# A change to a kernel

A Trainium2 kernel in raw Bass. Each change is traced through the code before it is run; then its result is given, and at the end why.

## The inputs

From the reference program:

~~~python
kernel_name = 'mk_conv_preact_d1_conv_nchw256_3b7cc1'
_drawn_inputs = setup_inputs
def setup_inputs(seed: int = 0):
    np.random.seed(seed)
    _w = jnp.asarray
    def _rec_inputs():
        import jax
        import jax.numpy as jnp
        _gk = jax.random.key(seed)
        x = -0.0003957 + 1 * jax.random.normal(jax.random.fold_in(_gk, 1), (16, 256, 56, 56), jnp.float32)
        return x
    x = _rec_inputs()
    def _L0_conv_setup():
        import jax, jax.numpy as jnp
        import numpy as np
        from jax import lax
        EPS = 0.0001
        K, STRIDE, PAD = (3, 1, 1)
        def _conv_nchw(x, w, stride, pad):
            return lax.conv_general_dilated(x, w, window_strides=(stride, stride), padding=[(pad, pad), (pad, pad)], dimension_numbers=('NCHW', 'OIHW', 'NCHW'))
        key = jax.random.key(seed)
        ks = jax.random.split(key, 6)
        N, C, H, W = (16, 256, 56, 56)
        Cout = 256
        return {'x': jax.random.normal(ks[0], (N, C, H, W), jnp.float32), 'bn_gamma': jax.random.uniform(ks[1], (C,), jnp.float32, 0.5, 1.5), 'bn_beta': jax.random.normal(ks[2], (C,), jnp.float32) * 0.1, 'conv_w': jax.random.normal(ks[3], (Cout, C, K, K), jnp.float32) * (1.0 / np.sqrt(C * K * K)), 'conv_b': jax.random.normal(ks[4], (Cout,), jnp.float32) * 0.01, 'beta_conv_b': jax.random.normal(ks[5], (1,), jnp.float32) * 0.01}
    _L0_conv_all = _L0_conv_setup()
    _L0_conv_in = {k: v for k, v in _L0_conv_all.items() if k in ('bn_gamma', 'bn_beta', 'conv_w', 'conv_b', 'beta_conv_b', )}
    del _L0_conv_all
    return {
        "x": x,
        "L0_conv_bn_gamma": _L0_conv_in["bn_gamma"],
        "L0_conv_bn_beta": _L0_conv_in["bn_beta"],
        "L0_conv_conv_w": _L0_conv_in["conv_w"],
        "L0_conv_conv_b": _L0_conv_in["conv_b"],
        "L0_conv_beta_conv_b": _L0_conv_in["beta_conv_b"],
    }
def setup_inputs(seed=0):
    import zlib
    import numpy as np
    out = dict(_drawn_inputs(seed))
    spreads = {}
    factors = {'L0_conv_conv_b': 8.0}
    for name, (base, spread) in spreads.items():
        noise = np.random.default_rng([zlib.crc32(name.encode()), seed]).standard_normal(out[name].shape)
        drawn = base * np.exp(spread * noise) if base else spread * noise
        out[name] = jnp.asarray(drawn.astype(out[name].dtype))
    for name, factor in factors.items():
        out[name] = (out[name] * factor).astype(out[name].dtype)
    return out
~~~

## The kernel

This version passes the check below. Parts that the changes do not touch are left out, as marked.

~~~python
from contextlib import ExitStack
import concourse.bass as bass
from concourse import mybir
F32 = mybir.dt.float32
F16 = mybir.dt.float16
U32 = mybir.dt.uint32
ALU = mybir.AluOpType
ACT = mybir.ActivationFunctionType
AX = mybir.AxisListType
P = 128
NI, C, H, W = 16, 256, 56, 56
CT = C // P
HR = H // 2
HPX = HR * W
J = W // 4
N = HR * J
K6 = 6
G4 = 2 * CT
UP = 60
GROUP = 8
GN_EPS, BN_EPS = 1e-5, 1e-4
SROWS = 7
SN = SROWS * W
SCH = HPX // SN
VPLANE = {0: 0, 5: 1, 1: 2, 2: 3, 3: 4, 4: 5}
BANKS = (1, 3, 2, 4, 0, 5)
C_GROUP, C_SEL, C_TRI, C_COUNT = 0, P, P + 15, P + 15 + P
C_WIDTH = C_COUNT + W
def conv_preact(nc, x, w_t, gamma, beta, conv_b, beta_b, consts, map_rows, out):
    x_v = x.rearrange("n (c p) (h r) w -> n c h p (r w)", p=P, h=2)
    out_v = out.rearrange("n (c p) (h r) w -> n c h p (r w)", p=P, h=2)
    x_pairs = x_v[1:NI - 1].rearrange("(i k) c h p f -> i k c h p f", k=2)
    w_v = w_t.rearrange("(c p) t o -> p c (t o)", p=P)
    with ExitStack() as ctx:
        def sb(name, shape, dt=F32):
            return ctx.enter_context(nc.sbuf_tensor(name, shape, dt))
        def sem(name):
            return ctx.enter_context(nc.semaphore(name))
        xb = sb("xb", [P, 2, G4, HPX])
        U = sb("U", [P, CT, 2, K6, 3, C], F16)
        V = sb("V", [P, 2, CT, K6, (H + 2) * J], F16)
        u = sb("u", [P, HR, UP], F16)
        T = sb("T", [P, K6, N], F16)
        T4 = sb("T4", [P, 4, N], F16)
        cq = sb("cq", [P, 4, N], F16)
        aq = sb("aq", [P, 2, N], F16)
        r = sb("r", [P, CT, HPX])
        ssum = sb("ssum", [P, HPX])
        shi = sb("shi", [P, HPX], F16)
# ... lines 50 to 64 left out
        mxb = sb("mxb", [P, C])
        scl = sb("scl", [P, C])
        inv_s = sb("inv_s", [P, CT])
        neg_inv = sb("neg_inv", [P, CT])
        st = sb("st", [P, 2, CT, 8, 6])
# ... lines 70 to 74 left out
        AB = sb("AB", [P, NI, 2, CT])
        eps = sb("eps", [P, 2])
        ab = sb("ab", [P, 2, 2, CT])
        scratch = V[:, :, :, :, :].rearrange("p a c k n -> p (a c k n)").bitcast(F32)
        wt = scratch[:, 0:CT * 9 * C].rearrange("p (c a b o) -> p c a b o", c=CT, a=3, b=3)
        wtmp = scratch[:, CT * 9 * C:CT * 9 * C + 6 * 3 * C].rearrange("p (k a o) -> p k a o", k=6, a=3)
        acc = ctx.enter_context(nc.psum_tensor("acc", [P, K6, 512], F32))
        csum = ctx.enter_context(nc.psum_tensor("csum", [P, 512], F32))
        box = ctx.enter_context(nc.psum_tensor("box", [P, 512], F32))
        w_in, vec_in, cst_in = sem("w_in"), sem("vec_in"), sem("cst_in")
        x_in = [[sem(f"x_in{a}{g}") for g in range(G4)] for a in range(2)]
        x_out = [[sem(f"x_out{a}{g}") for g in range(G4)] for a in range(2)]
        stats_read, aggr_done, mv_done = sem("stats_read"), sem("aggr_done"), sem("mv_done")
        wmax, wall, wrow, wscale = sem("wmax"), sem("wall"), sem("wrow"), sem("wscale")
        w_pool, w_act, scale_ready = sem("w_pool"), sem("w_act"), sem("scale_ready")
        step, dev_ready, grp = sem("step"), sem("dev_ready"), sem("grp")
        var_ready, root_out, coef_ready = (
            sem(s) for s in ("var_ready", "root_out", "coef_ready"))
        pads, weights_ready = sem("pads"), sem("weights_ready")
        ab_ready, u_ready, t_ready, t4_ready, cq_done, aq_done, v_ready = (
            sem(s) for s in ("ab_ready", "u_ready", "t_ready", "t4_ready", "cq_done", "aq_done", "v_ready"))
        hi_ready, lo_ready = sem("hi_ready"), sem("lo_ready")
        abs_done, q_ready, s_ready, cs_done, cs8_ready, crow_in = (
            sem(s) for s in ("abs_done", "q_ready", "s_ready", "cs_done", "cs8_ready", "crow_in"))
        hpart, hsum_ready, box_done, bm_ready, bm_stored = (
            sem(s) for s in ("hpart", "hsum_ready", "box_done", "bm_ready", "bm_stored"))
        bmap_in = [sem(f"bmap_in{h}") for h in range(2)]
        m13_done, m24_done, m05_done, ev13, sd_done, y05_done, y_done, scaled, added = (
            sem(s) for s in ("m13_done", "m24_done", "m05_done", "ev13", "sd_done", "y05_done",
                             "y_done", "scaled", "added"))
        WA = 12
        WP = 15
        STAT_LOADS = 16 * (NI // 2)
        def arrived(n, parity):
            return STAT_LOADS + 8 * (n - parity)
        def at_least(eng, s, value):
            if not (isinstance(value, int) and value <= 0):
                eng.wait_ge(s, value)
        def columns_of_u(first, step, count):
            return u[:, :, first:first + 4 * J].rearrange(
                "p r (j q) -> p q r j", q=4)[:, 0:(count - 1) * step + 1:step]
        def planes(t):
            return t.rearrange("p q (r j) -> p q r j", j=J)
        block = ctx.enter_context(nc.Block())
        @block.sync
        def _(sp):
            def stat_loads(i, even):
                for o, a in enumerate((1, 0)):
                    for g in range(G4):
                        if not isinstance(i, int):
                            sp.wait_ge(stats_read, 8 * i - 8 + G4 * o + g + 1)
                        sp.dma_start(xb[:, a, g, :], x_v[even + a, g % 2, g // 2])\
                          .then_inc(x_in[a][g], 16)
            stat_loads(0, NI - 2)
            with sp.Fori(1, NI // 2) as i:
                stat_loads(i, i * -2 + (NI - 2))
            def crow_load(m):
                sp.wait_ge(cs8_ready, m + 1)
                at_least(sp, hsum_ready, m)
                for k in range(2 * SCH):
                    sp.dma_start(crow[SROWS * k:SROWS * (k + 1), 1:W + 1],
                                 cs8[k:k + 1, :].rearrange("a (r w) -> a r w", w=W)).then_inc(crow_in, 16)
            def store(n, a, g):
                sp.wait_ge(added, 4 * n + g + 1)
                sp.dma_start(out_v[n, g % 2, g // 2], xb[:, a, g, :]).then_inc(x_out[a][g], 16)
            def load(n, a, g, pair, ahead):
                src = x_v[n] if pair is None else x_pairs[pair + ahead // 2, ahead % 2]
                sp.wait_ge(x_out[a][g], 8 * (n - a))
                sp.dma_start(xb[:, a, g, :], src[g % 2, g // 2]).then_inc(x_in[a][g], 16)
            def image(n, a, loads, last_loads, prep, first=False, pair=None):
                sp.wait_ge(bm_ready, n + 1)
                sp.dma_start(map_rows[n].rearrange("(h i r j) -> h r i j", h=2, i=4, r=HR)[0],
                             bm[0:HR]).then_inc(bm_stored, 16)
                sp.dma_start(map_rows[n].rearrange("(h i r j) -> h r i j", h=2, i=4, r=HR)[1],
                             bm[HR:H]).then_inc(bm_stored, 16)
                sp.wait_ge(bm_stored, 32 * n + 32)
                for h in range(2):
                    if not first:
                        sp.wait_ge(scaled, 4 * n - 2 + 2 * h)
                    sp.dma_start(bmap[:, h, :],
                                 map_rows[bass.ds(n, 1), h * HPX:(h + 1) * HPX].to_broadcast([P, HPX]))\
                      .then_inc(bmap_in[h], 16)
                if not first:
                    store(n - 1, 1 - a, 3)
                    if last_loads:
                        load(n + 1, 1 - a, 3, pair, 2 - a)
                for g in range(3):
                    if prep and g == 2:
                        crow_load(n + 1)
                    store(n, a, g)
                    if loads:
                        load(n + 2, a, g, pair, 3 - a)
# ... lines 167 to 179 left out
        def _(pool):
            done = [0]
            def after_own():
                pool.wait_ge(w_pool, done[0])
            def signal(ins):
                ins.then_inc(w_pool, 1)
                done[0] += 1
# ... lines 187 to 212 left out
            for a in range(2):
                for ci in range(CT):
                    for e in (0, (H + 1) * J):
                        last = nc.gpsimd.memset(V[:, a, ci, :, e:e + J], 0.0)
                        last.then_inc(weights_ready, 1)
            def add_x(n, a, g):
                pool.wait_ge(scaled, 4 * n + g + 1)
                xv = xb[:, a, g, :].rearrange("p (r j i) -> p r j i", j=J, i=4)
                yv = y[:, g % 2].rearrange("p i (r j) -> p r j i", j=J)
                nc.gpsimd.tensor_tensor(xv, xv, yv, ALU.add).then_inc(added, 1)
            def sum_rest(m, h):
                pool.wait_ge(hi_ready, 2 * m + h + 1)
                nc.gpsimd.tensor_tensor(slo[:, :], ssum[:, :], shi[:, :], ALU.subtract).then_inc(lo_ready, 1)
            def image(n, a, prep=True, first=False):
                if not first:
                    add_x(n - 1, 1 - a, 3)
                add_x(n, a, 0)
                if prep:
                    sum_rest(n + 1, 0)
                add_x(n, a, 1)
                if prep:
                    sum_rest(n + 1, 1)
                add_x(n, a, 2)
            for g in range(G4):
                pool.wait_ge(u_ready, g + 1)
                if g:
                    pool.wait_ge(cq_done, g)
                nc.gpsimd.tensor_scalar(planes(T4[:, :]), columns_of_u(0, 1, 4), 0.0, 8.0, ALU.max, ALU.mult)\
                  .then_inc(t4_ready, 1)
            sum_rest(0, 0)
            sum_rest(0, 1)
            image(0, 0, first=True)
# ... lines 245 to 248 left out
            add_x(NI - 1, 1, 3)
        @block.scalar
        def _(act):
            for c in range(CT):
                act.dma_start(wt[:, c], w_v[:, c].rearrange("p (a b o) -> p a b o", a=3, b=3)).then_inc(w_in, 16)
            act.dma_start(cst[:, :], consts).then_inc(cst_in, 16)
            for k, v in enumerate((gamma, beta, conv_b)):
                act.dma_start(vec[:, k, :], v).then_inc(vec_in, 16)
            act.dma_start(bb[:, :], beta_b.to_broadcast([P, 1])).then_inc(vec_in, 16)
            for ci in range(CT):
                w0, w1, w2 = (wt[:, ci, :, d, :] for d in range(3))
# ... lines 260 to 280 left out
            def coefficients(m, a):
                src = AB[:, m:m + 1] if isinstance(m, int) else AB[:, bass.ds(m, 1)]
                nc.scalar.activation(ab[:, a:a + 1], src, ACT.Copy).then_inc(ab_ready, 1)
                act.wait_ge(ab_ready, m + 1)
            def signs(m, a, g, with_t4=True):
                s = 4 * m + g
                c = g % 2
                act.wait_ge(x_in[a][g], arrived(m, a))
                at_least(act, t_ready, 2 * s)
                at_least(act, t4_ready, s)
                nc.scalar.activation(u[:, :, 1:W + 1], xb[:, a, g, :].rearrange("p (r w) -> p r w", w=W),
                                     ACT.Sign, scale=ab[:, a, 0, c:c + 1], bias=ab[:, a, 1, c:c + 1])\
                  .then_inc(u_ready, 1)
                at_least(act, cq_done, s)
                at_least(act, aq_done, s)
                act.wait_ge(u_ready, s + 1)
                nc.scalar.activation(planes(T[:, 0:4]), columns_of_u(2, 1, 4), ACT.Relu, scale=2.0)\
                  .then_inc(t_ready, 1)
                if with_t4:
                    nc.scalar.activation(planes(T4[:, :]), columns_of_u(0, 1, 4), ACT.Relu, scale=8.0)\
                      .then_inc(t4_ready, 1)
                nc.scalar.activation(planes(T[:, 4:6]), columns_of_u(1, 2, 2), ACT.Relu, scale=4.0)\
                  .then_inc(t_ready, 1)
            def absolute(m, a, g):
                c, h = g % 2, g // 2
                act.wait_ge(x_in[a][g], arrived(m, a))
                at_least(act, s_ready, 2 * m + h)
                nc.scalar.activation(r[:, c, :], xb[:, a, g, :], ACT.Abs, scale=ab[:, a, 0, c:c + 1],
                                     bias=ab[:, a, 1, c:c + 1]).then_inc(abs_done, 1)
                if c == 1:
                    act.wait_ge(abs_done, 4 * m + g + 1)
                    nc.scalar.activation(r[:, c, :], r[:, c, :], ACT.Relu, scale=-1.0, bias=1.0)\
                      .then_inc(q_ready, 1)
            def sum_high(m, h):
                act.wait_ge(s_ready, 2 * m + h + 1)
                at_least(act, cs_done, 2 * m + h)
                nc.scalar.activation(shi[:, :], ssum[:, :], ACT.Copy).then_inc(hi_ready, 1)
            def channel_sums(m):
                act.wait_ge(cs_done, 2 * m + 2)
                at_least(act, crow_in, 128 * m)
                nc.scalar.activation(cs8[:, :], csum[0:2 * SCH, 0:SN], ACT.Copy, bias=float(P))\
                  .then_inc(cs8_ready, 1)
            def evacuate(n, g):
                act.wait_ge(m13_done, 4 * n + g + 1)
                at_least(act, sd_done, 2 * (4 * n + g))
                nc.scalar.activation(m13[:, :, :], acc[:, 0:2, 0:N], ACT.Copy,
                                     scale=inv_s[:, g % 2:g % 2 + 1]).then_inc(ev13, 1)
            act.wait_ge(coef_ready, 1)
            act.wait_ge(pads, 5)
            coefficients(0, 0)
            for g in range(G4):
                signs(0, 0, g, with_t4=False)
            for g in range(3):
                absolute(0, 0, g)
            sum_high(0, 0)
            absolute(0, 0, 3)
            def image(n, a, prep=True, first=False):
                if first:
                    act.wait_ge(scale_ready, 2)
                    evacuate(0, 0)
                    sum_high(0, 1)
                if prep:
                    coefficients(n + 1, 1 - a)
                for g in range(G4):
                    if prep and g == 3:
                        sum_high(n + 1, 1)
                    if prep:
                        signs(n + 1, 1 - a, g)
                    if first and g == 0:
                        channel_sums(0)
                    else:
                        evacuate(n, g)
                    if prep and g == 1:
                        sum_high(n + 1, 0)
                    if prep:
                        for k in ((0, 1), (2,), (3,), ())[g]:
                            absolute(n + 1, 1 - a, k)
                        if g == 3:
                            channel_sums(n + 1)
            image(0, 0, first=True)
            with act.Fori(0, (NI - 2) // 2) as i:
# ... lines 362 to 365 left out
        def _(pe):
# ... lines 367 to 381 left out
            def sums(m, h):
                pe.wait_ge(hi_ready, 2 * m + h + 1)
                pe.wait_ge(lo_ready, 2 * m + h + 1)
                if h == 0:
                    at_least(pe, cs8_ready, m)
                    if isinstance(m, int) and m == 0:
                        pe.wait_ge(coef_ready, 1)
                for k in range(SCH):
                    j = SCH * h + k
                    for part in (shi, slo):
                        last = nc.tensor.matmul(
                            csum[0:2 * SCH, 0:SN], sel[:, 7 - j:15 - j], part[:, k * SN:(k + 1) * SN],
                            start=(j == 0 and part is shi), stop=(j == 2 * SCH - 1 and part is slo))
                last.then_inc(cs_done, 1)
            def boxed(n):
                pe.wait_ge(hsum_ready, n + 1)
                at_least(pe, bm_ready, n)
                nc.tensor.matmul(box[:, 0:W], cst[0:H, C_TRI:C_TRI + P], hsum[:, 1, :],
                                 start=True, stop=True).then_inc(box_done, 1)
            def products(n, a, g, pair):
                h, co = g // 2, g % 2
                free, count = ((ev13, 1), (sd_done, 2), (y05_done, 1))[pair]
                at_least(pe, free, count * (4 * n + g))
                for b in (2 * pair, 2 * pair + 1):
                    k = BANKS[b]
                    for ci in range(CT):
                        for dy in range(3):
                            at = (HR * h + dy) * J
                            for part in range(2):
                                last = nc.tensor.matmul(
                                    acc[:, b, 0:N], U[:, ci, part, k, dy, co * P:(co + 1) * P],
                                    V[:, a, ci, VPLANE[k], at:at + N],
                                    start=(ci + dy + part == 0), stop=(ci == CT - 1 and dy == 2 and part == 1))
                last.then_inc((m13_done, m24_done, m05_done)[pair], 1)
            def image(n, a, prep=True, first=False):
                pe.wait_ge(v_ready, 4 * n + 4)
                for g in range(G4):
                    products(n, a, g, 0)
                    if first and g == 0:
                        sums(0, 0)
                    elif g == (1 if first else 0):
                        boxed(n)
                    if prep and g == 2:
                        sums(n + 1, 0)
                    products(n, a, g, 1)
                    if prep and g == 3:
                        sums(n + 1, 1)
                    if first and g == 0:
                        sums(0, 1)
                    products(n, a, g, 2)
            pe.wait_ge(weights_ready, 2 * 2 * CT)
            pe.wait_ge(root_out, 1)
            pe.wait_ge(var_ready, 1)
            image(0, 0, first=True)
            with pe.Fori(0, (NI - 2) // 2) as i:
# ... lines 437 to 440 left out
        def _(dve):
            steps = [0]
            def chain(ins):
                steps[0] += 1
                ins.then_inc(step, 1)
                dve.wait_ge(step, steps[0])
            nc.vector.memset(one[:, :], 1.0).then_inc(pads, 1)
            nc.vector.memset(u[:, :, :], 0.5).then_inc(pads, 1)
            nc.vector.memset(crow[:, :], 0.0).then_inc(pads, 1)
            nc.vector.memset(eps[:, 0:1], GN_EPS)
            nc.vector.memset(eps[:, 1:2], BN_EPS).then_inc(pads, 1)
            def statistics(i):
                for o, a in enumerate((1, 0)):
                    for g in range(G4):
                        c, h = g % 2, g // 2
                        dve.wait_ge(x_in[a][g], 16 * i + 16)
                        for k in range(4):
                            last = nc.vector.bn_stats(st[:, a, c, 4 * h + k], xb[:, a, g, k * N:(k + 1) * N])
                        last.then_inc(stats_read, 1)
                    for c in range(CT):
                        dve.wait_ge(stats_read, 8 * i + G4 * o + 3 + c)
                        nc.vector.memset(mark[:, a, c:c + 1], 0.0)
                        nc.vector.bn_aggr(mvt[:, a, c, :], st[:, a, c]).then_inc(aggr_done, 1)
                dve.wait_ge(aggr_done, 4 * i + 4)
                nc.vector.tensor_copy(mv[:, bass.ds(NI - 2 - 2 * i, 2)], mvt[:, :]).then_inc(mv_done, 1)
            statistics(0)
            dve.wait_ge(w_in, 16 * CT)
            for c in range(CT):
                chain(nc.vector.tensor_reduce((scl, mxb)[c][:, :], wt[:, c].rearrange("p a b o -> p o (a b)"),
                                              AX.X, ALU.max, apply_absolute_value=True))
            nc.vector.tensor_tensor(scl[:, :], scl[:, :], mxb[:, :], ALU.max).then_inc(wmax, 1)
            statistics(1)
            dve.wait_ge(wall, 1)
            chain(nc.vector.tensor_scalar(mxb[:, :], mxb[:, :], 1e-30, None, ALU.max))
            chain(nc.vector.tensor_scalar(mxb[:, :].bitcast(U32), mxb[:, :].bitcast(U32), 0x7F800000, None,
# ... lines 476 to 486 left out
            chain(nc.vector.tensor_scalar(rcount[:, :], cst[0:H, C_COUNT:C_COUNT + W], float(C), bb[0:H, :],
                                          ALU.mult, ALU.add))
            chain(nc.vector.reciprocal(rcount[:, :], rcount[:, :]))
            with dve.Fori(2, NI // 2) as i:
                statistics(i)
            mean = mv[:, :, :, 0].rearrange("p n c -> p (n c)")
            var = mv[:, :, :, 1].rearrange("p n c -> p (n c)")
# ... lines 494 to 532 left out
            chain(nc.vector.tensor_tensor(of_ab(1), of_ab(0), by_c(mg), ALU.mult))
            nc.vector.tensor_tensor(of_ab(1), all_n(off), of_ab(1), ALU.subtract).then_inc(coef_ready, 1)
            def transform(m, a, g):
                c, h = g % 2, g // 2
                s = 4 * m + g
                at = (1 + HR * h) * J
                vk = lambda k, n=1: V[:, a, c, VPLANE[k]:VPLANE[k] + n, at:at + N]
                if not (isinstance(m, int) and m == 0):
                    dve.wait_ge(m05_done, 4 * m - 4)
                at_least(dve, v_ready, s)
                dve.wait_ge(t_ready, 2 * s + 1)
                dve.wait_ge(t4_ready, s + 1)
                nc.vector.tensor_tensor(cq[:, :, :], T[:, 0:4], T4[:, :], ALU.subtract).then_inc(cq_done, 1)
                dve.wait_ge(t_ready, 2 * s + 2)
                nc.vector.tensor_tensor(aq[:, :, :], T[:, 2:6:3], T[:, 0:5:4], ALU.subtract).then_inc(aq_done, 1)
                dve.wait_ge(cq_done, s + 1)
                nc.vector.tensor_tensor(vk(0, 2), cq[:, 2:4], cq[:, 0:2], ALU.subtract)
                nc.vector.scalar_tensor_tensor(out=vk(1), in0=cq[:, 2:3], scalar=6.0, in1=cq[:, 1:2],
                                               op0=ALU.add, op1=ALU.add)
                nc.vector.tensor_tensor(vk(2), cq[:, 2:3], cq[:, 1:2], ALU.subtract)
                dve.wait_ge(aq_done, s + 1)
                nc.vector.tensor_tensor(vk(3), aq[:, 0:1], aq[:, 1:2], ALU.add)
                nc.vector.tensor_tensor(vk(4), aq[:, 0:1], aq[:, 1:2], ALU.subtract).then_inc(v_ready, 1)
            def pair_sum(m, h):
                dve.wait_ge(abs_done, 4 * m + 2 * h + 1)
                dve.wait_ge(q_ready, 2 * m + h + 1)
                at_least(dve, lo_ready, 2 * m + h)
                nc.vector.scalar_tensor_tensor(out=ssum[:, :], in0=r[:, 0, :], scalar=1.0, in1=r[:, 1, :],
                                               op0=ALU.min, op1=ALU.subtract).then_inc(s_ready, 1)
            def columns(n):
                dve.wait_ge(crow_in, 128 * n + 128)
                nc.vector.tensor_tensor(hsum[:, 0, :], crow[:, 0:W], crow[:, 1:W + 1], ALU.add)\
                  .then_inc(hpart, 1)
                dve.wait_ge(hpart, n + 1)
                at_least(dve, box_done, n)
                nc.vector.tensor_tensor(hsum[:, 1, :], hsum[:, 0, :], crow[:, 2:W + 2], ALU.add)\
                  .then_inc(hsum_ready, 1)
            def beta_map(n):
                dve.wait_ge(box_done, n + 1)
                at_least(dve, bm_stored, 32 * n)
                nc.vector.scalar_tensor_tensor(
                    out=bm[:, :, :].rearrange("p i j -> p j i"),
                    in0=box[0:H, 0:W].rearrange("p (j i) -> p j i", i=4), scalar=bb[0:H, :],
                    in1=rcount[:, :].rearrange("p (j i) -> p j i", i=4), op0=ALU.add, op1=ALU.mult)\
                  .then_inc(bm_ready, 1)
            def sums_and_differences(n, g):
                co = g % 2
                dve.wait_ge(m24_done, 4 * n + g + 1)
                dve.wait_ge(ev13, 4 * n + g + 1)
                for k, scale in ((0, inv_s), (2, neg_inv)):
                    nc.vector.scalar_tensor_tensor(
                        out=sd[:, k:k + 2], in0=acc[:, 2:4, 0:N], scalar=scale[:, co:co + 1], in1=m13[:, :],
                        op0=ALU.mult, op1=ALU.add).then_inc(sd_done, 1)
            def finish(n, g):
                co, h = g % 2, g // 2
                s = 4 * n + g
                yb = y[:, g % 2]
                dve.wait_ge(m05_done, s + 1)
                dve.wait_ge(sd_done, 2 * s + 2)
# ... lines 592 to 601 left out
                nc.vector.tensor_tensor(yb[:, 0], yb[:, 0], sd[:, 1], ALU.add)
                nc.vector.scalar_tensor_tensor(out=yb[:, 3], in0=sd[:, 3], scalar=8.0, in1=yb[:, 3],
                                               op0=ALU.mult, op1=ALU.add).then_inc(y_done, 1)
                dve.wait_ge(y_done, s + 1)
                dve.wait_ge(bmap_in[h], 16 * n + 16)
                flat = yb.rearrange("p i n -> p (i n)")
                nc.vector.scalar_tensor_tensor(out=flat, in0=flat, scalar=vec[:, 2, co:co + 1], in1=bmap[:, h, :],
                                               op0=ALU.add, op1=ALU.mult).then_inc(scaled, 1)
            dve.wait_ge(weights_ready, 2 * 2 * CT)
            for g in range(G4):
                transform(0, 0, g)
            for h in range(2):
                pair_sum(0, h)
            def image(n, a, prep=True, first=False):
                if first:
                    transform(1, 1, 0)
                    sums_and_differences(0, 0)
                    columns(0)
                    beta_map(0)
                for g in range(G4):
                    if not first and g == 0:
                        columns(n)
                    if prep and g == 1:
                        pair_sum(n + 1, 0)
                    if g > 0:
                        finish(n, g - 1)
                    elif not first:
                        finish(n - 1, 3)
                        beta_map(n)
                    if not (first and g == 0):
                        if prep:
                            transform(n + 1, 1 - a, g)
                        sums_and_differences(n, g)
                    if prep and g == 2:
                        pair_sum(n + 1, 1)
            image(0, 0, first=True)
# ... lines 638 to 642 left out
def kernel(x, L0_conv_bn_gamma, L0_conv_bn_beta, L0_conv_conv_w, L0_conv_conv_b, L0_conv_beta_conv_b):
# ... lines 644 to 646 left out
    def column(v):
        return np.ascontiguousarray(np.asarray(v).reshape(CT, P).T)
# ... lines 649 to 653 left out
    rows = np.arange(H)
# ... lines 655 to 668 left out
    args = {name: nc.dram_tensor(name, v.shape, F32, kind="ExternalInput").ap() for name, v in arrays.items()}
    map_rows = nc.dram_tensor("map_rows", (NI, H * W), F32, kind="Internal").ap()
    out = nc.dram_tensor("out", (NI, C, H, W), F32, kind="ExternalOutput").ap()
# ... lines 672 to 676 left out
~~~

## The check

Each version is built for the chip and then run in the instruction-level simulator with its race detector on. The run must end, and the outputs must be finite and agree with the reference within bounds. A version can fail by a data race, a semaphore race, a deadlock, NaN or inf, wrong values, a read of memory that it has not written, or a refusal by the build. The simulator fills memory that was never written with NaN and refuses most reads of bytes that still belong to an earlier tile.

## Change 1, to the kernel above

~~~diff
--- before.py
+++ after.py
@@ -14,6 +14,7 @@
 HPX = HR * W
 J = W // 4
 N = HR * J
+NX = N + J
 K6 = 6
 G4 = 2 * CT
 UP = 60
@@ -36,14 +37,14 @@
             return ctx.enter_context(nc.sbuf_tensor(name, shape, dt))
         def sem(name):
             return ctx.enter_context(nc.semaphore(name))
-        xb = sb("xb", [P, 2, G4, HPX])
+        xb = sb("xb", [P, 2, CT, 2, HPX])
         U = sb("U", [P, CT, 2, K6, 3, C], F16)
         V = sb("V", [P, 2, CT, K6, (H + 2) * J], F16)
-        u = sb("u", [P, HR, UP], F16)
-        T = sb("T", [P, K6, N], F16)
-        T4 = sb("T4", [P, 4, N], F16)
-        cq = sb("cq", [P, 4, N], F16)
-        aq = sb("aq", [P, 2, N], F16)
+        u = sb("u", [P, HR + 1, UP], F16)
+        T = sb("T", [P, K6, NX], F16)
+        T4 = sb("T4", [P, 4, NX], F16)
+        cq = sb("cq", [P, 4, NX], F16)
+        aq = sb("aq", [P, 2, NX], F16)
         r = sb("r", [P, CT, HPX])
         ssum = sb("ssum", [P, HPX])
         shi = sb("shi", [P, HPX], F16)
@@ -91,11 +92,11 @@
         var_ready, root_out, coef_ready = (
             sem(s) for s in ("var_ready", "root_out", "coef_ready"))
         pads, weights_ready = sem("pads"), sem("weights_ready")
-        ab_ready, u_ready, t_ready, t4_ready, cq_done, aq_done, v_ready = (
-            sem(s) for s in ("ab_ready", "u_ready", "t_ready", "t4_ready", "cq_done", "aq_done", "v_ready"))
+        ab_ready, u_ready, t_ready, cq_done, aq_done, v_ready = (
+            sem(s) for s in ("ab_ready", "u_ready", "t_ready", "cq_done", "aq_done", "v_ready"))
         hi_ready, lo_ready = sem("hi_ready"), sem("lo_ready")
-        abs_done, q_ready, s_ready, cs_done, cs8_ready, crow_in = (
-            sem(s) for s in ("abs_done", "q_ready", "s_ready", "cs_done", "cs8_ready", "crow_in"))
+        clip, abs_done, q_ready, s_ready, cs_done, cs8_ready, crow_in = (
+            sem(s) for s in ("clip", "abs_done", "q_ready", "s_ready", "cs_done", "cs8_ready", "crow_in"))
         hpart, hsum_ready, box_done, bm_ready, bm_stored = (
             sem(s) for s in ("hpart", "hsum_ready", "box_done", "bm_ready", "bm_stored"))
         bmap_in = [sem(f"bmap_in{h}") for h in range(2)]
@@ -110,11 +111,11 @@
         def at_least(eng, s, value):
             if not (isinstance(value, int) and value <= 0):
                 eng.wait_ge(s, value)
-        def columns_of_u(first, step, count):
-            return u[:, :, first:first + 4 * J].rearrange(
-                "p r (j q) -> p q r j", q=4)[:, 0:(count - 1) * step + 1:step]
-        def planes(t):
-            return t.rearrange("p q (r j) -> p q r j", j=J)
+        def chunk(a, g):
+            return xb[:, a, g % 2, g // 2, :]
+        def rows_of(m, g):
+            halo = isinstance(m, int) and m == 0
+            return (HR * (g // 2) + halo * (g // 2), HR + (-halo if g // 2 else halo))
         block = ctx.enter_context(nc.Block())
         @block.sync
         def _(sp):
@@ -123,8 +124,10 @@
                     for g in range(G4):
                         if not isinstance(i, int):
                             sp.wait_ge(stats_read, 8 * i - 8 + G4 * o + g + 1)
-                        sp.dma_start(xb[:, a, g, :], x_v[even + a, g % 2, g // 2])\
+                        sp.dma_start(chunk(a, g), x_v[even + a, g % 2, g // 2])\
                           .then_inc(x_in[a][g], 16)
+            for c in range(CT):
+                sp.dma_start(wt[:, c], w_v[:, c].rearrange("p (a b o) -> p a b o", a=3, b=3)).then_inc(w_in, 16)
             stat_loads(0, NI - 2)
             with sp.Fori(1, NI // 2) as i:
                 stat_loads(i, i * -2 + (NI - 2))
@@ -136,11 +139,11 @@
                                  cs8[k:k + 1, :].rearrange("a (r w) -> a r w", w=W)).then_inc(crow_in, 16)
             def store(n, a, g):
                 sp.wait_ge(added, 4 * n + g + 1)
-                sp.dma_start(out_v[n, g % 2, g // 2], xb[:, a, g, :]).then_inc(x_out[a][g], 16)
+                sp.dma_start(out_v[n, g % 2, g // 2], chunk(a, g)).then_inc(x_out[a][g], 16)
             def load(n, a, g, pair, ahead):
                 src = x_v[n] if pair is None else x_pairs[pair + ahead // 2, ahead % 2]
                 sp.wait_ge(x_out[a][g], 8 * (n - a))
-                sp.dma_start(xb[:, a, g, :], src[g % 2, g // 2]).then_inc(x_in[a][g], 16)
+                sp.dma_start(chunk(a, g), src[g % 2, g // 2]).then_inc(x_in[a][g], 16)
             def image(n, a, loads, last_loads, prep, first=False, pair=None):
                 sp.wait_ge(bm_ready, n + 1)
                 sp.dma_start(map_rows[n].rearrange("(h i r j) -> h r i j", h=2, i=4, r=HR)[0],
@@ -217,7 +220,7 @@
                         last.then_inc(weights_ready, 1)
             def add_x(n, a, g):
                 pool.wait_ge(scaled, 4 * n + g + 1)
-                xv = xb[:, a, g, :].rearrange("p (r j i) -> p r j i", j=J, i=4)
+                xv = chunk(a, g).rearrange("p (r j i) -> p r j i", j=J, i=4)
                 yv = y[:, g % 2].rearrange("p i (r j) -> p r j i", j=J)
                 nc.gpsimd.tensor_tensor(xv, xv, yv, ALU.add).then_inc(added, 1)
             def sum_rest(m, h):
@@ -233,12 +236,6 @@
                 if prep:
                     sum_rest(n + 1, 1)
                 add_x(n, a, 2)
-            for g in range(G4):
-                pool.wait_ge(u_ready, g + 1)
-                if g:
-                    pool.wait_ge(cq_done, g)
-                nc.gpsimd.tensor_scalar(planes(T4[:, :]), columns_of_u(0, 1, 4), 0.0, 8.0, ALU.max, ALU.mult)\
-                  .then_inc(t4_ready, 1)
             sum_rest(0, 0)
             sum_rest(0, 1)
             image(0, 0, first=True)
@@ -249,8 +246,6 @@
             add_x(NI - 1, 1, 3)
         @block.scalar
         def _(act):
-            for c in range(CT):
-                act.dma_start(wt[:, c], w_v[:, c].rearrange("p (a b o) -> p a b o", a=3, b=3)).then_inc(w_in, 16)
             act.dma_start(cst[:, :], consts).then_inc(cst_in, 16)
             for k, v in enumerate((gamma, beta, conv_b)):
                 act.dma_start(vec[:, k, :], v).then_inc(vec_in, 16)
@@ -282,33 +277,35 @@
                 src = AB[:, m:m + 1] if isinstance(m, int) else AB[:, bass.ds(m, 1)]
                 nc.scalar.activation(ab[:, a:a + 1], src, ACT.Copy).then_inc(ab_ready, 1)
                 act.wait_ge(ab_ready, m + 1)
-            def signs(m, a, g, with_t4=True):
+            def signs(m, a, g):
                 s = 4 * m + g
-                c = g % 2
+                c, h = g % 2, g // 2
+                row, rows = rows_of(m, g)
                 act.wait_ge(x_in[a][g], arrived(m, a))
-                at_least(act, t_ready, 2 * s)
-                at_least(act, t4_ready, s)
-                nc.scalar.activation(u[:, :, 1:W + 1], xb[:, a, g, :].rearrange("p (r w) -> p r w", w=W),
-                                     ACT.Sign, scale=ab[:, a, 0, c:c + 1], bias=ab[:, a, 1, c:c + 1])\
-                  .then_inc(u_ready, 1)
+                if rows > HR:
+                    act.wait_ge(x_in[a][g + 2], arrived(m, a))
+                at_least(act, t_ready, 3 * s)
+                nc.scalar.activation(
+                    u[:, 0:rows, 1:W + 1],
+                    xb[:, a, c, :, :].rearrange("p h (r w) -> p (h r) w", w=W)[:, row:row + rows],
+                    ACT.Sign, scale=ab[:, a, 0, c:c + 1], bias=ab[:, a, 1, c:c + 1]).then_inc(u_ready, 1)
                 at_least(act, cq_done, s)
                 at_least(act, aq_done, s)
                 act.wait_ge(u_ready, s + 1)
-                nc.scalar.activation(planes(T[:, 0:4]), columns_of_u(2, 1, 4), ACT.Relu, scale=2.0)\
-                  .then_inc(t_ready, 1)
-                if with_t4:
-                    nc.scalar.activation(planes(T4[:, :]), columns_of_u(0, 1, 4), ACT.Relu, scale=8.0)\
-                      .then_inc(t4_ready, 1)
-                nc.scalar.activation(planes(T[:, 4:6]), columns_of_u(1, 2, 2), ACT.Relu, scale=4.0)\
-                  .then_inc(t_ready, 1)
+                col = lambda first, step, count: u[:, 0:rows, first:first + 4 * J].rearrange(
+                    "p r (j q) -> p q r j", q=4)[:, 0:(count - 1) * step + 1:step]
+                view = lambda t: t[:, :, 0:rows * J].rearrange("p q (r j) -> p q r j", j=J)
+                nc.scalar.activation(view(T[:, 0:4]), col(2, 1, 4), ACT.Relu, scale=2.0).then_inc(t_ready, 1)
+                nc.scalar.activation(view(T4[:, :]), col(0, 1, 4), ACT.Relu, scale=8.0).then_inc(t_ready, 1)
+                nc.scalar.activation(view(T[:, 4:6]), col(1, 2, 2), ACT.Relu, scale=4.0).then_inc(t_ready, 1)
             def absolute(m, a, g):
                 c, h = g % 2, g // 2
                 act.wait_ge(x_in[a][g], arrived(m, a))
                 at_least(act, s_ready, 2 * m + h)
-                nc.scalar.activation(r[:, c, :], xb[:, a, g, :], ACT.Abs, scale=ab[:, a, 0, c:c + 1],
+                nc.scalar.activation(r[:, c, :], chunk(a, g), ACT.Abs, scale=ab[:, a, 0, c:c + 1],
                                      bias=ab[:, a, 1, c:c + 1]).then_inc(abs_done, 1)
                 if c == 1:
-                    act.wait_ge(abs_done, 4 * m + g + 1)
+                    act.wait_ge(abs_done, 4 * (m - 1) + g + 1)
                     nc.scalar.activation(r[:, c, :], r[:, c, :], ACT.Relu, scale=-1.0, bias=1.0)\
                       .then_inc(q_ready, 1)
             def sum_high(m, h):
@@ -328,15 +325,14 @@
             act.wait_ge(coef_ready, 1)
             act.wait_ge(pads, 5)
             coefficients(0, 0)
-            for g in range(G4):
-                signs(0, 0, g, with_t4=False)
-            for g in range(3):
-                absolute(0, 0, g)
+            signs(0, 0, 0)
+            signs(0, 0, 1)
             sum_high(0, 0)
-            absolute(0, 0, 3)
+            signs(0, 0, 2)
+            signs(0, 0, 3)
+            act.wait_ge(scale_ready, 2)
             def image(n, a, prep=True, first=False):
                 if first:
-                    act.wait_ge(scale_ready, 2)
                     evacuate(0, 0)
                     sum_high(0, 1)
                 if prep:
@@ -346,15 +342,15 @@
                         sum_high(n + 1, 1)
                     if prep:
                         signs(n + 1, 1 - a, g)
-                    if first and g == 0:
-                        channel_sums(0)
-                    else:
+                    if not (first and g == 0):
                         evacuate(n, g)
                     if prep and g == 1:
                         sum_high(n + 1, 0)
                     if prep:
                         for k in ((0, 1), (2,), (3,), ())[g]:
                             absolute(n + 1, 1 - a, k)
+                            if first and g == k == 0:
+                                channel_sums(0)
                         if g == 3:
                             channel_sums(n + 1)
             image(0, 0, first=True)
@@ -414,21 +410,26 @@
                                     start=(ci + dy + part == 0), stop=(ci == CT - 1 and dy == 2 and part == 1))
                 last.then_inc((m13_done, m24_done, m05_done)[pair], 1)
             def image(n, a, prep=True, first=False):
-                pe.wait_ge(v_ready, 4 * n + 4)
+                if not first:
+                    pe.wait_ge(v_ready, 4 * n + 4)
                 for g in range(G4):
+                    if first and g % 2 == 0:
+                        pe.wait_ge(v_ready, g + 2)
                     products(n, a, g, 0)
-                    if first and g == 0:
-                        sums(0, 0)
-                    elif g == (1 if first else 0):
+                    if first and g == 1:
+                        sums(0, 1)
+                    if not first and g == 0:
                         boxed(n)
                     if prep and g == 2:
                         sums(n + 1, 0)
                     products(n, a, g, 1)
+                    if first and g == 1:
+                        boxed(0)
                     if prep and g == 3:
                         sums(n + 1, 1)
+                    products(n, a, g, 2)
                     if first and g == 0:
-                        sums(0, 1)
-                    products(n, a, g, 2)
+                        sums(0, 0)
             pe.wait_ge(weights_ready, 2 * 2 * CT)
             pe.wait_ge(root_out, 1)
             pe.wait_ge(var_ready, 1)
@@ -449,13 +450,18 @@
             nc.vector.memset(crow[:, :], 0.0).then_inc(pads, 1)
             nc.vector.memset(eps[:, 0:1], GN_EPS)
             nc.vector.memset(eps[:, 1:2], BN_EPS).then_inc(pads, 1)
+            for c in range(CT):
+                dve.wait_ge(w_in, 16 * (c + 1))
+                chain(nc.vector.tensor_reduce((scl, mxb)[c][:, :], wt[:, c].rearrange("p a b o -> p o (a b)"),
+                                              AX.X, ALU.max, apply_absolute_value=True))
+            nc.vector.tensor_tensor(scl[:, :], scl[:, :], mxb[:, :], ALU.max).then_inc(wmax, 1)
             def statistics(i):
                 for o, a in enumerate((1, 0)):
                     for g in range(G4):
                         c, h = g % 2, g // 2
                         dve.wait_ge(x_in[a][g], 16 * i + 16)
                         for k in range(4):
-                            last = nc.vector.bn_stats(st[:, a, c, 4 * h + k], xb[:, a, g, k * N:(k + 1) * N])
+                            last = nc.vector.bn_stats(st[:, a, c, 4 * h + k], chunk(a, g)[:, k * N:(k + 1) * N])
                         last.then_inc(stats_read, 1)
                     for c in range(CT):
                         dve.wait_ge(stats_read, 8 * i + G4 * o + 3 + c)
@@ -464,12 +470,6 @@
                 dve.wait_ge(aggr_done, 4 * i + 4)
                 nc.vector.tensor_copy(mv[:, bass.ds(NI - 2 - 2 * i, 2)], mvt[:, :]).then_inc(mv_done, 1)
             statistics(0)
-            dve.wait_ge(w_in, 16 * CT)
-            for c in range(CT):
-                chain(nc.vector.tensor_reduce((scl, mxb)[c][:, :], wt[:, c].rearrange("p a b o -> p o (a b)"),
-                                              AX.X, ALU.max, apply_absolute_value=True))
-            nc.vector.tensor_tensor(scl[:, :], scl[:, :], mxb[:, :], ALU.max).then_inc(wmax, 1)
-            statistics(1)
             dve.wait_ge(wall, 1)
             chain(nc.vector.tensor_scalar(mxb[:, :], mxb[:, :], 1e-30, None, ALU.max))
             chain(nc.vector.tensor_scalar(mxb[:, :].bitcast(U32), mxb[:, :].bitcast(U32), 0x7F800000, None,
@@ -487,7 +487,7 @@
             chain(nc.vector.tensor_scalar(rcount[:, :], cst[0:H, C_COUNT:C_COUNT + W], float(C), bb[0:H, :],
                                           ALU.mult, ALU.add))
             chain(nc.vector.reciprocal(rcount[:, :], rcount[:, :]))
-            with dve.Fori(2, NI // 2) as i:
+            with dve.Fori(1, NI // 2) as i:
                 statistics(i)
             mean = mv[:, :, :, 0].rearrange("p n c -> p (n c)")
             var = mv[:, :, :, 1].rearrange("p n c -> p (n c)")
@@ -533,29 +533,48 @@
             chain(nc.vector.tensor_tensor(of_ab(1), of_ab(0), by_c(mg), ALU.mult))
             nc.vector.tensor_tensor(of_ab(1), all_n(off), of_ab(1), ALU.subtract).then_inc(coef_ready, 1)
             def transform(m, a, g):
-                c, h = g % 2, g // 2
-                s = 4 * m + g
-                at = (1 + HR * h) * J
-                vk = lambda k, n=1: V[:, a, c, VPLANE[k]:VPLANE[k] + n, at:at + N]
+                c, s = g % 2, 4 * m + g
+                row, rows = rows_of(m, g)
+                at, n = (1 + row) * J, rows * J
+                vk = lambda k, count=1: V[:, a, c, VPLANE[k]:VPLANE[k] + count, at:at + n]
                 if not (isinstance(m, int) and m == 0):
                     dve.wait_ge(m05_done, 4 * m - 4)
                 at_least(dve, v_ready, s)
-                dve.wait_ge(t_ready, 2 * s + 1)
-                dve.wait_ge(t4_ready, s + 1)
-                nc.vector.tensor_tensor(cq[:, :, :], T[:, 0:4], T4[:, :], ALU.subtract).then_inc(cq_done, 1)
-                dve.wait_ge(t_ready, 2 * s + 2)
-                nc.vector.tensor_tensor(aq[:, :, :], T[:, 2:6:3], T[:, 0:5:4], ALU.subtract).then_inc(aq_done, 1)
+                dve.wait_ge(t_ready, 3 * s + 2)
+                nc.vector.tensor_tensor(cq[:, :, 0:n], T[:, 0:4, 0:n], T4[:, :, 0:n], ALU.subtract)\
+                  .then_inc(cq_done, 1)
+                dve.wait_ge(t_ready, 3 * s + 3)
+                nc.vector.tensor_tensor(aq[:, :, 0:n], T[:, 2:6:3, 0:n], T[:, 0:5:4, 0:n], ALU.subtract)\
+                  .then_inc(aq_done, 1)
                 dve.wait_ge(cq_done, s + 1)
-                nc.vector.tensor_tensor(vk(0, 2), cq[:, 2:4], cq[:, 0:2], ALU.subtract)
-                nc.vector.scalar_tensor_tensor(out=vk(1), in0=cq[:, 2:3], scalar=6.0, in1=cq[:, 1:2],
+                nc.vector.tensor_tensor(vk(0, 2), cq[:, 2:4, 0:n], cq[:, 0:2, 0:n], ALU.subtract)
+                nc.vector.scalar_tensor_tensor(out=vk(1), in0=cq[:, 2:3, 0:n], scalar=6.0, in1=cq[:, 1:2, 0:n],
                                                op0=ALU.add, op1=ALU.add)
-                nc.vector.tensor_tensor(vk(2), cq[:, 2:3], cq[:, 1:2], ALU.subtract)
+                nc.vector.tensor_tensor(vk(2), cq[:, 2:3, 0:n], cq[:, 1:2, 0:n], ALU.subtract)
                 dve.wait_ge(aq_done, s + 1)
-                nc.vector.tensor_tensor(vk(3), aq[:, 0:1], aq[:, 1:2], ALU.add)
-                nc.vector.tensor_tensor(vk(4), aq[:, 0:1], aq[:, 1:2], ALU.subtract).then_inc(v_ready, 1)
+                nc.vector.tensor_tensor(vk(3), aq[:, 0:1, 0:n], aq[:, 1:2, 0:n], ALU.add)
+                nc.vector.tensor_tensor(vk(4), aq[:, 0:1, 0:n], aq[:, 1:2, 0:n], ALU.subtract)\
+                  .then_inc(v_ready, 1)
+            def clipped(h):
+                for c in range(CT):
+                    dve.wait_ge(x_in[0][2 * h + c], arrived(0, 0))
+                    nc.vector.tensor_scalar(r[:, c, :], chunk(0, 2 * h + c), AB[:, 0, 0, c:c + 1],
+                                            AB[:, 0, 1, c:c + 1], ALU.mult, ALU.add).then_inc(clip, 1)
+                for c in range(CT):
+                    dve.wait_ge(clip, 5 * h + c + 1)
+                    nc.vector.tensor_scalar(r[:, c, :].bitcast(U32), r[:, c, :].bitcast(U32), 0x7FFFFFFF, None,
+                                            ALU.bitwise_and).then_inc(clip, 1)
+                dve.wait_ge(clip, 5 * h + 4)
+                nc.vector.tensor_scalar(r[:, 1, :], r[:, 1, :], 1.0, 1.0, ALU.min, ALU.subtract)\
+                  .then_inc(clip, 1)
+            def clipped_sum(h):
+                dve.wait_ge(clip, 5 * h + 5)
+                at_least(dve, lo_ready, h)
+                nc.vector.scalar_tensor_tensor(out=ssum[:, :], in0=r[:, 0, :], scalar=1.0, in1=r[:, 1, :],
+                                               op0=ALU.min, op1=ALU.add).then_inc(s_ready, 1)
             def pair_sum(m, h):
-                dve.wait_ge(abs_done, 4 * m + 2 * h + 1)
-                dve.wait_ge(q_ready, 2 * m + h + 1)
+                dve.wait_ge(abs_done, 4 * (m - 1) + 2 * h + 1)
+                dve.wait_ge(q_ready, 2 * (m - 1) + h + 1)
                 at_least(dve, lo_ready, 2 * m + h)
                 nc.vector.scalar_tensor_tensor(out=ssum[:, :], in0=r[:, 0, :], scalar=1.0, in1=r[:, 1, :],
                                                op0=ALU.min, op1=ALU.subtract).then_inc(s_ready, 1)
@@ -583,9 +602,8 @@
                     nc.vector.scalar_tensor_tensor(
                         out=sd[:, k:k + 2], in0=acc[:, 2:4, 0:N], scalar=scale[:, co:co + 1], in1=m13[:, :],
                         op0=ALU.mult, op1=ALU.add).then_inc(sd_done, 1)
-            def finish(n, g):
-                co, h = g % 2, g // 2
-                s = 4 * n + g
+            def outputs(n, g):
+                co, s = g % 2, 4 * n + g
                 yb = y[:, g % 2]
                 dve.wait_ge(m05_done, s + 1)
                 dve.wait_ge(sd_done, 2 * s + 2)
@@ -602,36 +620,47 @@
                 nc.vector.tensor_tensor(yb[:, 0], yb[:, 0], sd[:, 1], ALU.add)
                 nc.vector.scalar_tensor_tensor(out=yb[:, 3], in0=sd[:, 3], scalar=8.0, in1=yb[:, 3],
                                                op0=ALU.mult, op1=ALU.add).then_inc(y_done, 1)
-                dve.wait_ge(y_done, s + 1)
+            def scale_outputs(n, g):
+                co, h = g % 2, g // 2
+                yb = y[:, g % 2]
+                dve.wait_ge(y_done, 4 * n + g + 1)
                 dve.wait_ge(bmap_in[h], 16 * n + 16)
                 flat = yb.rearrange("p i n -> p (i n)")
                 nc.vector.scalar_tensor_tensor(out=flat, in0=flat, scalar=vec[:, 2, co:co + 1], in1=bmap[:, h, :],
                                                op0=ALU.add, op1=ALU.mult).then_inc(scaled, 1)
             dve.wait_ge(weights_ready, 2 * 2 * CT)
-            for g in range(G4):
-                transform(0, 0, g)
             for h in range(2):
-                pair_sum(0, h)
+                clipped(h)
+                transform(0, 0, 2 * h)
+                clipped_sum(h)
+                transform(0, 0, 2 * h + 1)
+            def finish(n, g):
+                outputs(n, g)
+                scale_outputs(n, g)
             def image(n, a, prep=True, first=False):
                 if first:
+                    sums_and_differences(0, 0)
+                    outputs(0, 0)
                     transform(1, 1, 0)
-                    sums_and_differences(0, 0)
                     columns(0)
                     beta_map(0)
-                for g in range(G4):
-                    if not first and g == 0:
+                    sums_and_differences(0, 1)
+                    pair_sum(1, 0)
+                    transform(1, 1, 1)
+                    scale_outputs(0, 0)
+                for g in range(2 if first else 0, G4):
+                    if g == 0:
                         columns(n)
                     if prep and g == 1:
                         pair_sum(n + 1, 0)
                     if g > 0:
                         finish(n, g - 1)
-                    elif not first:
+                    else:
                         finish(n - 1, 3)
                         beta_map(n)
-                    if not (first and g == 0):
-                        if prep:
-                            transform(n + 1, 1 - a, g)
-                        sums_and_differences(n, g)
+                    if prep:
+                        transform(n + 1, 1 - a, g)
+                    sums_and_differences(n, g)
                     if prep and g == 2:
                         pair_sum(n + 1, 1)
             image(0, 0, first=True)
~~~

### Trace

1. Hunks in order.
- `NX = N + J` = 392 + 14 = 406.
- `xb` becomes [P,2,CT,2,HPX]; `u` gains a row; `T`, `T4`, `cq`, `aq` widen to NX.
- `t4_ready` goes and `clip` comes. `chunk` and `rows_of` replace `columns_of_u` and `planes`.
- Sync: chunk addressing, and the two `wt` loads move here, ahead of the statistics loads.
- Pool: the T4 prologue goes, and `add_x` uses `chunk`.
- Scalar: the `wt` loads go; `signs` takes a halo row and increments `t_ready` three times; `abs_done` waits shift by one image; the prologue and the place of `channel_sums(0)` change.
- PE: first-image waits split by half; `sums` and `boxed` move.
- Vector: the weight maximum moves to the front with `wait_ge(w_in, 16 * (c + 1))`; `statistics(1)` joins the loop; `transform` is widened; `clipped` and `clipped_sum` are new; `finish` is split; the first image is reordered.

2. Does `chunk(a, g)` name one region everywhere? It is `xb[:, a, g % 2, g // 2, :]`. Loads, stores, statistics and `add_x` all use it. The `signs` view merges h and r; the stride of h is HPX = 28*56, so rows run from 0 to 55 without a gap. Addressing agrees.

3. Is the halo arithmetic right? `rows_of(0, 0)` gives (0, 29) and `rows_of(0, 2)` gives (29, 27); other images give (0, 28) and (28, 28). V is written at 14..420 for the first half of image 0 and 420..798 for the second, while the pads stand at 0..14 and 798..812. PE half 0 reads up to 2*14 + 392 = 420, which two transforms cover, one per channel tile; `pe.wait_ge(v_ready, g + 2)` gives 2 at g=0 and 4 at g=2. `u` has 29 rows and its memset covers them all. `signs` also waits `x_in[a][g + 2]` when rows exceed HR. The halo closes on those waits.

4. Do the renumbered counters meet? For s=0, `t_ready` reaches 1 after T[0:4], 2 after T4 and 3 after T[4:6]; Vector waits 2 and 3. For s=4 it waits 14 and 15, with 12 already counted. `signs` waits `t_ready` 3s before rewriting `u`, and `cq_done`, `aq_done` ≥ s before rewriting T. The removed `t4_ready` wait on T4 is covered by `dve.wait_ge(t_ready, 3 * s + 2)`. Image 0 no longer increments `abs_done` or `q_ready`, so image 1 starts at 1 with `4 * (m - 1)`. For m=15, g=3 the wait is 60, the total after fifteen images. These counts fit.

5. Are the new `clip` steps ordered and equal in value? Each h adds five: two affine operations, two bitwise ands, one min-subtract. The waits are 5h+1, 5h+2, 5h+4 and 5h+5, all on one in-order engine. `clipped(1)` rewrites `r` after `clipped_sum(0)` read it; in between, `transform(0, 0, 1)` waits on its own later `cq_done` ≥ 2. The sum is min(|z0|,1) + min(|z1|,1) − 1, the same as the old min − relu(1 − |z1|). Scalar's `absolute(1, ...)` waits `s_ready` 2 before it takes `r`. Nothing wrong inside this block.

6. Who orders the AB operands that `clipped` reads? The last write is `nc.vector.tensor_tensor(of_ab(1), ...).then_inc(coef_ready, 1)`, which is not chained. Vector then waits `weights_ready` 8 and `x_in[0][0]` ≥ 128, and reads `AB[:, 0, 1, c:c + 1]`. No printed Vector wait names `coef_ready`; Scalar, the former first reader, does wait on it. Pool increments `weights_ready`, and part of its weight code is left out, so a hidden transitive order cannot be excluded. On VectorE the Trainium skill says that the pipeline flush does not make a same-engine read-after-write safe. On the printed lines this is an unordered read, late in the kernel.

7. Can `wait_ge(w_in, 16)` be met by the wrong load? Sync issues, back to back with no wait between,
`sp.dma_start(wt[:, c], ...).then_inc(w_in, 16)` for c = 0 and 1. Vector runs `dve.wait_ge(w_in, 16 * (c + 1))`, which is 16 for c=0, and then reduces `wt[:, 0]`. Before the change the only printed Vector wait was `dve.wait_ge(w_in, 16 * CT)` = 32, which needs both loads. Now two loads in flight share one semaphore, and a threshold of 16 does not say which load met it. The DMA page of the Trainium skill states that completion is not FIFO per issuing engine, and that with two DMAs in flight on one semaphore such a wait can pass before the first has landed. Being on the same Sync queue therefore gives no order.

8. Is there another order between the two loads? The neighbouring lines on Sync are the `for c in range(CT)` loop itself and then `stat_loads(0, NI - 2)`; the first `stats_read` wait comes only with i=1. Vector's earlier work is memsets. Other partial waits compare well: `x_in[a][g]` has one load in flight because of `stats_read` or `x_out`, `bmap_in` is one semaphore per h, and `crow_in` and `bm_stored` are awaited at their full totals. The `w_in` wait of 16 is the lone partial wait over two concurrent loads, so the question stays open against the change.

9. Does the reordered first image deadlock? PE: products(0) pairs 0 to 2 need nothing but V; `sums(0,0)` needs `hi_ready` 1 and `lo_ready` 1, from `sum_high(0,0)` and `sum_rest(0,0)`. Scalar: `evacuate(0,0)`, `sum_high(0,1)` after `cs_done` 1, `signs(1,1,0)`, `absolute(1,1,0)`, then `channel_sums(0)` after `cs_done` 2, which PE reaches after products(1) pair 0, needing only `ev13` 1. Vector: `sums_and_differences(0,0)`, `outputs(0,0)`, `transform(1,1,0)`, then `columns(0)`. PE's `boxed(0)` follows products(1) pair 1, which needs `sd_done` 2, already given. No cycle in the printed order.

10. Does the statistics loop still meet its loads? `dve.Fori(1, NI // 2)` covers i = 1..7, with `x_in` 32..128, and Sync gates i on `stats_read`. The weight maximum now precedes `statistics(0)`, and its only input is `w_in`, issued first on Sync. Counts hold.

11. Weighing. Values, halo, new counters and first-image order trace cleanly. Two faults remain. The unchained AB read in step 6 would be a data race met late. The `w_in` threshold of 16 in step 7 is met almost at the start of the kernel, on printed lines alone, and has exactly the form of a wait that either of two unordered increments can satisfy. The forecast is a semaphore race on `w_in`, with the AB race behind it should the checker treat the two loads as ordered.

Verdict before the run: it fails with a semaphore race (chance of passing: 12 in 100).

### Result

The version failed with a semaphore race.

~~~text
SemaphoreRace: DVE (I-2454) waits for semaphore $100 w_in >= 16, which can be met by SP (I-52) (incremented it to 16) and also by SP (I-53) (incremented it to 32): on hardware the wait may pass after either.
~~~

## Trying a fix

Step 7 found it: SP I-52 and I-53 are the two `wt` loads, bringing `w_in` to 16 and 32, and DVE I-2454 waits for 16. Vector must await both. Step 6's missing `coef_ready` wait, also an incomplete order before a read, is supplied as well.

~~~diff
--- before.py
+++ after.py
@@ -452,5 +452,5 @@
             nc.vector.memset(eps[:, 1:2], BN_EPS).then_inc(pads, 1)
             for c in range(CT):
-                dve.wait_ge(w_in, 16 * (c + 1))
+                dve.wait_ge(w_in, 16 * CT)
                 chain(nc.vector.tensor_reduce((scl, mxb)[c][:, :], wt[:, c].rearrange("p a b o -> p o (a b)"),
                                               AX.X, ALU.max, apply_absolute_value=True))
@@ -630,4 +630,5 @@
                                                op0=ALU.add, op1=ALU.mult).then_inc(scaled, 1)
             dve.wait_ge(weights_ready, 2 * 2 * CT)
+            dve.wait_ge(coef_ready, 1)
             for h in range(2):
                 clipped(h)
~~~

With CT = 2 the wait is 32, which only both `w_in` increments can supply. Both loads stand before every Sync wait, so no cycle arises. The `coef_ready` increment precedes its new wait on Vector, orders the AB write before `clipped`, and adds no count. The remaining risk is another fault hidden in the reordered first image, or a conflict with left-out lines, for instance over `r`. Chance of passing: 82 in 100.

The patched version passed the check.

The run confirms that waiting for the full `w_in` total of 32, together with the `coef_ready` wait, passes; the patched version was not run on a chip. The patch cures the race but adds more order than needed: reducing `wt[:, 0]` now waits for both loads, so its overlap with the second load goes. One semaphore per load would keep it. The `coef_ready` line was not tested alone, so its need is not proven.

## Why change 1 failed

The rule is that a wait for at least a count identifies a DMA only if no other DMA in flight can supply that count. It comes from the Trainium skill's DMA page: completion is not FIFO per issuing engine. Before the change, the printed Vector wait `dve.wait_ge(w_in, 16 * CT)` protected these lines by asking for the full total.

The fault could show on a chip. The same page says that two DMAs in flight on one semaphore let such a wait pass early, with stale data measured on trn2. Here `tensor_reduce` could read part of `wt[:, 0]` before it lands (not run).

The trace in hindsight. The forecast was right, and steps 7 and 8 decided it. Recounted: `clip` 5 per half, `t_ready` 14 and 15 at s=4, the `abs_done` wait of 60 at m=15, halo 14..420 and 420..798 all agree with the code. Step 6's doubt about AB rested partly on left-out weight code. The patched version adds `dve.wait_ge(coef_ready, 1)` before `clipped`, so it does not have that gap; the result does not show whether the checker would have objected there. Step 9's claim of no deadlock is not contradicted: the patched version, with the same printed first-image order, ends.

To carry over. When a wait for the total of several DMA loads on one semaphore is split into per-load thresholds, check whether more than one load can be in flight; if so, a partial threshold that another load in flight can supply identifies no load, even on one queue.
